# Graph layer with edge means, linear attention and top-two expert routing

A Trainium2 kernel in raw Bass, and a series of changes to it. Each change is traced through the code, then its result is given.

The Pool queue adds edge rows into four DRAM tables with accumulating indirect DMAs, the sync queue loads them back into the `table_sb` views, and the vector queue sums them and divides by the counts before it raises `mean_ready`. The tensor queue transposes the means, the scalar queue copies them to `aggT`, and a `gnn` loop over the node tiles runs the two-layer network, the normalisation and the router on the tensor, scalar and vector queues. Routing goes in five batches: each batch's two copies of its rows, in `xl_all` and in a `second_rows` buffer laid over `same` or `edges`, are scattered to `routed`, and expert steps in six slots read them from there. All order between queues comes from counted semaphores. T is 25, since a view of T * 80 words must fit 2048, the last batch starts at 22 and the residual loop takes tiles in fives; NBK is then 7.

## The inputs

The reference program's inputs, by name, type and shape:

~~~text
x: float32 [3125, 256]
src: int32 [53125]
dst: int32 [53125]
edge_attr_64: float32 [53125, 64]
L0_gnn_u: float32 [64, 128]
L0_gnn_W1: float32 [448, 512]
L0_gnn_b1: float32 [512]
L0_gnn_W2: float32 [512, 256]
L0_gnn_b2: float32 [256]
L0_mix_Wqkv: float32 [768, 256]
L0_mix_bqkv: float32 [768]
L0_mix_Wproj: float32 [256, 256]
L0_mix_bproj: float32 [256]
L0_mix_temperature: float32 [1, 8, 1, 1]
L0_ffn_router_w: float32 [8, 256]
L0_ffn_w1: float32 [8, 256, 256]
L0_ffn_b1: float32 [8, 256]
L0_ffn_w2: float32 [8, 256, 256]
L0_ffn_b2: float32 [8, 256]
~~~

## The kernel

This version passes the check below. Parts that the changes do not touch are left out, as marked.

~~~python
import concourse.bass as bass
from concourse import mybir
from contextlib import ExitStack
fp32 = mybir.dt.float32
bf16 = mybir.dt.bfloat16
i32 = mybir.dt.int32
u32 = mybir.dt.uint32
ALU = mybir.AluOpType
ACT = mybir.ActivationFunctionType
AX = mybir.AxisListType
def gps_layer(nc, x, src_col, src_row, edge_attr, u_in, W1, b1, W2, b2, WqkvT, bqkv, WprojT, bproj, temperature,
              routerT, ew1, eb1, ew2, eb2, out):
    N, C = x.shape
    P = 125
    T = N // P
    EA = edge_attr.shape[1]
    ET = src_col.shape[1]
    CH = 16
    NCH = ET // CH
    G4 = 4
    NGR = ET // G4
    TW = 80
    TROWS = 3328
    SR = 16
    OR = 32
    PRE = 4
    XC = 5
    HID = W1.shape[1]
    MC = HID // 128
    KC = C // 128
    H = temperature.shape[0]
    D = C // H
    E = ew1.shape[0]
    OFF = 16
    QC = OFF * D // 128
    LF = 16 + D + 1
    VE = D + 1
    VW = 64
    SB = 6
    REG = N + 128
    NS = 2 * N // 128 + E
    BATCHES = ((0, 6), (6, 12), (12, 17), (17, 22), (22, T))
    XF = C + 2
    F = EA + 1
    BPB = 4
    NBK = (T - 1) // BPB + 1
    BANK = 512
    LN_EPS = 1e-5
    EPS2 = 1e-24
    SC = float(D) ** 0.25
# ... lines 51 to 53 left out
    with ctx:
        def sb(name, shape, dt=fp32):
            return ctx.enter_context(nc.sbuf_tensor(name, shape, dt))
        def sem(name):
            return ctx.enter_context(nc.semaphore(name))
        tables = [nc.dram_tensor(f"edge_sums{k}", (TROWS, TW), fp32, kind="Internal").ap() for k in range(G4)]
        hpre_dram = nc.dram_tensor("hpre_rows", (T * 128, MC * P), fp32, kind="Internal").ap()
        routed = nc.dram_tensor("routed_rows", (E * REG + 128, XF), fp32, kind="Internal").ap()
        youts = nc.dram_tensor("expert_outputs", (2 * N, C), fp32, kind="Internal").ap()
# ... lines 63 to 85 left out
        NBR = 4 + 2 * E
# ... lines 87 to 110 left out
        def carve(shape, dt=fp32, parts=None, at=None):
            n = 1
            for s in shape[1:]:
                n *= s
            words = (n + 1) // 2 if dt == bf16 else n
            o = r1_off[0] if at is None else at
            if at is None:
                r1_off[0] += words
            assert o + words <= 16500, o + words
            v = r1[0:shape[0], o:o + words]
            if dt != fp32:
                v = v.bitcast(dt)
                if dt == bf16:
                    v = v[:, 0:n]
            if len(shape) == 3:
                v = v.rearrange("p (a b) -> p a b", a=shape[1])
            elif len(shape) == 4:
                v = v.rearrange("p (a b c) -> p a b c", a=shape[1], b=shape[2])
            elif len(shape) == 5:
                v = v.rearrange("p (a b c d) -> p a b c d", a=shape[1], b=shape[2], c=shape[3])
            return v
# ... lines 132 to 177 left out
        chosen = carve([P, 2, T, E])
        both = carve([P, E * most])
        upto = carve([P, E * most])
        picked = carve([P, 2, most, E])
        rows_f = carve([P, 2, most])
        keeps = {n_: carve([P, E * n_]) for n_ in sorted({t1 - t0 for t0, t1 in BATCHES})}
        carry = carve([P, E])
        runner = carve([P, T])
        red = carve([P, T])
        second_rows = (same[:, :, :].rearrange("p r c -> p (r c)"), edges[:, :, :, :].rearrange("p h c f -> p (h c f)"))
        second_rows = [w[:, 0:most * XF].rearrange("p (t f) -> p t f", t=most) for w in second_rows]
        e_n = carve([128, E])
        e_i = carve([128, E], i32)
        e_pad = carve([128, E])
        e_end = carve([128, E])
        past = carve([128, NS, E])
        pasts = carve([128, NS, E])
        exp_f = carve([128, NS])
        row_f = carve([128, NS])
# ... lines 197 to 203 left out
        FT = 5
        rank8 = sb("rank8", [P, E])
        NW = E * KC * C
# ... lines 207 to 216 left out
        ps = ctx.enter_context(nc.psum_tensor("ps", [128, 8 * BANK], fp32))
        def bank(b, parts=128, a=0, z=BANK):
            return ps[0:parts, b * BANK + a:b * BANK + z]
# ... lines 220 to 286 left out
        NJ = H + 2
# ... lines 288 to 342 left out
        PARTS = ((0, 112), (112, P))
        def wait(eng, s, n):
            if not (isinstance(n, int) and n <= 0):
                eng.wait_ge(s, n)
        def hold(eng, s, n):
            if isinstance(n, int):
                wait(eng, s, n)
            else:
                eng.wait_ge(s, n)
                eng.sem_inc(gate)
        def tiles(body, behind, between=()):
            between = dict(between)
            for t in range(T + behind):
                if t in between:
                    between[t]()
                body(t, t % 2, t // 2)
        def table_sb(k):
            w = (srow[:, 0, :].bitcast(fp32), srow[:, 1, :].bitcast(fp32), same[:, :, :].rearrange("p r c -> p (r c)"),
                 edges[:, :, :, :].rearrange("p h c f -> p (h c f)"))[k]
            return w[0:P, 0:T * TW].rearrange("p (t f) -> p t f", t=T)
        def edge_sum(j):
            return j // CH, j // CH % 2, j % CH
        def before1(t):
            return PRE + (3 * min(t, T) + 1) // 2
        def before2(t):
            return before1(T) + min(NGR - before1(T), -(-(NGR - before1(T)) * min(t, T) // (T - 1)))
        def pass1_groups(t):
            return list(range(before1(t), before1(t + 1))) if t < T else []
        def pass2_groups(t):
            return list(range(before2(t), before2(t + 1))) if t < T else []
        def dedup_at(g):
            if g < PRE:
                return g % 2, 250
            if g < before1(T):
                return 0, 250
            return 5, 0
        def q_home(u):
            return bank((0, 6)[u], P, 0, C)
        def outputs_of(g):
            if g < 2:
                at_ = (srow[:, :, :].rearrange("p h c -> p (h c)").bitcast(fp32), sums[:, :, :].rearrange("p r f -> p (r f)"))[g]
                return at_[0:P, 0:2 * FT * C].rearrange("p (a t c) -> p a t c", a=2, t=FT)
            w = 2 * FT * C
            return r2t[0:P, (g - 2) * w:(g - 1) * w].rearrange("p (a t c) -> p a t c", a=2, t=FT)
        def step_at(st, d):
            s, h, nth = st
            return s + d, (h + d) % SB, nth + (h + d) // SB
        def steps(eng, body, lo, ahead):
            n = (NS - ahead - lo) // SB
            body([(s, s % SB, s // SB) for s in range(lo)])
            with eng.Fori(0, n) as i:
                body([(i * SB + (lo + k), (lo + k) % SB, i + (lo + k) // SB) for k in range(SB)])
            body([(s, s % SB, s // SB) for s in range(lo + n * SB, NS + 2)])
        def some(st):
            return not isinstance(st[0], int) or 0 <= st[0] < NS
        def inside(t):
            return not isinstance(t, int) or 0 <= t < T
        def overlapped(v, u, h0, nh, off):
            w = v[:, u, h0:h0 + nh, off:]
            return bass.AP(w.tensor, w.offset, [w.ap[0], [2 * D, nh], [1, OFF - off], [1, D]])
        def split(t, j):
            return t * (NJ // 2) + (j // 2 + 1)
        @block.sync
        def _(sp):
            def load_rows(c):
                wait(sp, same_ready, CH * (c - 1))
                sp.dma_start(srow[:, c % 2, :], src_row[c * CH:(c + 1) * CH, :].rearrange("c p -> (c p)")
                             .rearrange("(a n) -> a n", a=1).to_broadcast([128, CH * 128])).then_inc(srow_loaded[c % 2], 16)
            def load_edges(c):
                wait(sp, dedup_ps, CH // G4 * (c - 1))
                sp.dma_start(edges[:, c % 2, :, 0:EA], edge_attr.rearrange("(p j) f -> p j f", p=128)[:, c * CH:(c + 1) * CH, :]
                             ).then_inc(edges_loaded[c % 2], 16)
# ... lines 415 to 422 left out
            def load_x(c):
                for a, z in PARTS:
                    sp.dma_start(x_res[a:z, c * XC:(c + 1) * XC, :], xv[a:z, c * XC:(c + 1) * XC, :]).then_inc(x_loaded[c], 16)
            def load_late(dst, s, slow=False):
                sp.dma_start(dst, s, allow_slow_non_contiguous=slow).then_inc(w_loaded, 16)
# ... lines 428 to 455 left out
            for k in range(G4):
                sp.wait_ge(added[k], 16 * NGR)
                for a, z in PARTS:
                    sp.dma_start(table_sb(k)[a:z], tables[k][0:N, :].rearrange("(p t) f -> p t f", p=P)[a:z]).then_inc(tables_back[k], 16)
            hv = hpre_dram.rearrange("(t p) c -> t p c", p=128)
            def load_hpre(t, u, k):
                if not inside(t):
                    return
                wait(sp, hsum_ready, t - 1)
                sp.dma_start(hpre2[:, u, :], hv[bass.ds(t, 1), :, :].rearrange("a p c -> (a p) c")).then_inc(hpre_back[u], 16)
            sp.wait_ge(x1_ready, T)
            sp.wait_ge(hpre_stored[0], 16 * (T // 2 + 1))
            sp.wait_ge(hpre_stored[1], 16 * (T // 2))
            load_hpre(0, 0, 0)
            load_hpre(1, 1, 0)
            for k in range(KC):
                for dst, w in ((ew1_s, ew1), (ew2_s, ew2)):
                    sp.dma_start(dst[:, k, :].rearrange("p (e n) -> p e n", e=E),
                                 w.rearrange("e (k p) n -> k p e n", p=128)[k]).then_inc(ew_loaded, 16)
            sp.wait_ge(consts, 19)
            sp.dma_start(routed[E * REG:E * REG + 128, :], pad_rows[:, :]).then_inc(spare_filled, 16)
            for t in (2, 3):
                load_hpre(t, t % 2, 0)
            for t in range(4, T):
                load_hpre(t, t % 2, 0)
            sp.wait_ge(pads_ready, 1)
            for e in range(E):
                row = sp.value_load(pad_row[0:1, e:e + 1], min_val=0, max_val=E * REG - 128)
                sp.dma_start(routed[bass.ds(row, 128), :], pad_rows[:, :]).then_inc(pads_put, 16)
            sp.wait_ge(table_ready, 1)
            for c in range(2):
                sp.wait_ge(routed_rows[c], 16 * T)
            sp.wait_ge(spare_filled, 16)
            sp.wait_ge(pads_put, 16 * E)
            def load_steps(sts):
                for s, h, nth in filter(some, sts):
                    row = sp.value_load(row_i[0:1, bass.ds(s, 1)], min_val=0, max_val=E * REG)
                    wait(sp, ys_ready, s - (SB - 1))
                    wait(sp, idx_ready, s - (SB - 1))
                    sp.dma_start(xs[:, h, :], routed[bass.ds(row, 128), :]).then_inc(xs_loaded[h], 16)
            steps(sp, load_steps, SB, 0)
            for h in range(SB):
# ... lines 498 to 510 left out
        def _(pool):
            n = [0]
            def iota(v, pattern, cm=0):
                pool.iota(v, pattern, base=0, channel_multiplier=cm,
                          allow_small_or_imprecise_dtypes=True).then_inc(consts, 1)
            pool.memset(edges[:, :, :, EA:F], 1.0).then_inc(edges_one, 1)
            pool.memset(zeros[:, :], 0.0).then_inc(consts, 1)
            pool.iota(spare_row[:, :], [[0, 1]], base=N, channel_multiplier=1,
                      allow_small_or_imprecise_dtypes=True).then_inc(consts, 1)
            pool.memset(below[:, :], 1.0).then_inc(consts, 1)
            pool.memset(ones[:, :], 1.0).then_inc(consts, 1)
            pool.memset(ident[:, :], 0.0).then_inc(consts, 1)
            pool.memset(upper[:, :], -1.0).then_inc(consts, 1)
            pool.iota(rank8[:, :], [[-1, E]], base=E, channel_multiplier=0,
# ... lines 525 to 527 left out
            iota(step_row[:, :], [[128, NS]])
            pool.memset(pad_rows[:, 0:C + 1], 0.0).then_inc(consts, 1)
            pool.memset(bias_more[:, :], 0.0).then_inc(bias_zeroed, 1)
            pool.iota(pad_rows[:, C + 1:XF], [[0, 1]], base=2 * N, channel_multiplier=1,
# ... lines 532 to 552 left out
            def pool_link(ins):
                n[0] += 1
                ins.then_inc(pool_step, 1)
                pool.wait_ge(pool_step, n[0])
# ... lines 557 to 563 left out
            for g in range(NGR):
                if g % (CH // G4) == 0:
                    pool.wait_ge(addr_ready, g // (CH // G4) + 1)
                pool.wait_ge(sums_ready, g + 1)
                for k in range(G4):
                    j = g * G4 + k
                    if g == 0:
                        pool.wait_ge(tables_zeroed[k], 16)
                    wait(pool, added[k], 16 * g)
                    pool.indirect_dma_start(out=tables[k], out_offset=bass.IndirectOffsetOnAxis(ap=addr[:, j:j + 1], axis=0),
                                            in_=sums[:, j % OR, :], in_offset=None, compute_op=ALU.add).then_inc(added[k], 16)
            pool.wait_ge(x1_ready, T)
            pool.memset(aggT[EA:EA + 1, :], 1.0).then_inc(agg_one, 1)
            pool.wait_ge(hpre_stored[0], 16 * (T // 2 + 1))
            pool.wait_ge(hpre_stored[1], 16 * (T // 2))
            pool.memset(xl_all[96:128, :, :], 0.0).then_inc(rows_clear, 1)
            pool.wait_ge(mean_ready, 1)
            for b in range(2):
                pool.memset(second_rows[b][96:128, :, :], 0.0).then_inc(rows_clear, 1)
            for b, (t0, t1) in enumerate(BATCHES):
                pool.wait_ge(meta_ready, b + 1)
                pool.wait_ge(second_kept, t1)
                for c in range(2):
                    for t in range(t0, t1):
                        rows = xl_all[:, t, :] if c == 0 else second_rows[b % 2][:, t - t0, :]
                        pool.indirect_dma_start(out=routed,
                                                out_offset=bass.IndirectOffsetOnAxis(ap=row_idx[:, c, t:t + 1], axis=0),
                                                in_=rows, in_offset=None, bounds_check=E * REG + 127,
                                                oob_is_err=False).then_inc(routed_rows[c], 16)
            for g in range(T // FT):
                xv = x_res[:, g * FT:(g + 1) * FT, :]
                pool.tensor_tensor(xv, xv, xl_all[0:P, g * FT:(g + 1) * FT, 0:C], ALU.add).then_inc(residual, 1)
            def scatter_outputs(sts):
                for s, h, nth in filter(some, sts):
                    hold(pool, ys_ready, s + 1)
                    hold(pool, idx_ready, s + 1)
                    pool.indirect_dma_start(out=youts, out_offset=bass.IndirectOffsetOnAxis(ap=y_idx[:, h:h + 1], axis=0),
                                            in_=ys[:, h, :], in_offset=None, bounds_check=2 * N - 1, oob_is_err=False).then_inc(ys_stored[h], 16)
            steps(pool, scatter_outputs, SB, 0)
        @block.scalar
        def _(act):
            def load(dst, s, done):
                act.dma_start(dst, s).then_inc(done, 16)
# ... lines 607 to 616 left out
            def sums_copy(g):
                b, c0 = dedup_at(g)
                act.wait_ge(dedup_ps, g + 1)
                wait(act, added[G4 - 1], 16 * (g - OR // G4 + 2))
                r0 = g % (OR // G4) * G4
                act.activation(sums[:, r0:r0 + G4, 0:F], bank(b, 128, c0, c0 + G4 * F).rearrange("p (k f) -> p k f", k=G4),
                               ACT.Copy).then_inc(sums_ready, 1)
            def x_sums(c):
                act.wait_ge(x_loaded[c], 32)
                for t in range(c * XC, (c + 1) * XC):
                    act.activation(x_dev[:, t % XC, :], x_res[:, t, :], ACT.Copy, accum_out=x_sum[:, t:t + 1]).then_inc(x_stats, 1)
                act.wait_ge(x_stats, c * (2 * XC + 2) + XC)
                here = slice(c * XC, (c + 1) * XC)
                act.activation(neg_mean[:, here], x_sum[:, here], ACT.Copy, scale=-1.0 / C).then_inc(x_stats, 1)
            def x_squares(c):
                here = slice(c * XC, (c + 1) * XC)
# ... lines 633 to 636 left out
                act.wait_ge(x_stats, c * (2 * XC + 2) + 2 * XC + 1)
                act.activation(rstd[:, here], rstd[:, here], ACT.Copy, scale=1.0 / C, bias=LN_EPS).then_inc(x_stats, 1)
                act.wait_ge(x_stats, (c + 1) * (2 * XC + 2))
                act.activation(rstd[:, here], rstd[:, here], ACT.Sqrt).then_inc(std_ready, 1)
# ... lines 641 to 649 left out
            def xT_copy(t, u):
                if not inside(t):
                    return
                wait(act, xT_ps, t + 1)
                wait(act, kv_ps, t - 1)
                act.activation(xT[:, u, :, :], bank(0, 128, 0, KC * P).rearrange("p (k c) -> p k c", k=KC),
                               ACT.Copy).then_inc(xT_ready, 1)
            def pass1(t, u, k):
                if inside(t):
# ... lines 659 to 662 left out
                    act.activation(kdup[:, u, :, :].rearrange("p h (a d) -> p h a d", a=2),
                                   bank(1 + u, P, 0, C).rearrange("p (h d) -> p h d", h=H).unsqueeze(2)
                                   .to_broadcast([P, H, 2, D]), ACT.Copy).then_inc(kdup_ready, 1)
                    wait(act, m_added, t - 1)
                    act.activation(vn[:, u, :, 0:D], bank(1 + u, P, C, 2 * C).rearrange("p (h d) -> p h d", h=H),
                                   ACT.Copy, scale=1.0 / N).then_inc(vn_ready, 1)
                    act.activation(phi[:, u, :, 0, :], bank(1 + u, P, 0, C).rearrange("p (h d) -> p h d", h=H),
                                   ACT.Square).then_inc(ksq_ready, 1)
                    hold(act, xT_ready, t + 1)
                    act.activation(xT_all[:, :, bass.ds(t * P, P)], xT[:, u, :, :], ACT.Copy).then_inc(xT_kept, 1)
                    xT_copy(t + 1, 1 - u)
                    for g in gs[1:]:
# ... lines 675 to 685 left out
            def q_square(t, u):
                if not inside(t):
                    return
                wait(act, q_ps, t + 1)
                wait(act, qssq_ready, t - 1)
                act.activation(sqs[:, u, :], q_home(u), ACT.Square).then_inc(qsq_ready, 1)
            def q_root(t, u):
                if not inside(t):
                    return
                wait(act, qinv_ready, t + 1)
                act.activation(rr[:, u, :], r2[:, u, :], ACT.Sqrt).then_inc(qroot_ready, 1)
            def attn_copy(t, u):
                if not inside(t):
                    return
                wait(act, attnT_ps, t + 1)
                act.activation(attnT[:, u, :, :], bank(7, 128, 0, KC * P).rearrange("p (k c) -> p k c", k=KC),
                               ACT.Copy).then_inc(attnT_ready, 1)
            def pass2(t, u, k):
                if inside(t):
                    for j in range(NJ):
                        rows = 2 * LF if j == H else 128
                        if j < NJ - 1:
                            wait(act, grp_ps[j % 2], split(t, j))
                            wait(act, y_added, t * (H // 2 + 1) + max(j // 2 - 1, 0))
                            act.activation(phT[0:rows, j // 2 % 2 * 2 + j % 2, :], bank(1 + j % 2, rows, 0, QC * P),
                                           ACT.Copy).then_inc(grp_ready[j % 2], 1)
                        else:
                            wait(act, grp_ps[j % 2], split(t, j))
                            wait(act, hpre_stored[u], k * 16)
                            act.activation(hpre[:, u, :], bank(1 + j % 2, 128, 0, MC * P), ACT.Copy).then_inc(grp_ready[j % 2], 1)
                            hold(act, grp_ready[j % 2], split(t, j))
                            act.dma_start(hpre_dram[bass.ds(t * 128, 128), :], hpre[:, u, :]).then_inc(hpre_stored[u], 16)
                        for g in pass2_groups(t)[{5: 0, 7: 1, 8: 2}.get(j, NGR):][:1]:
                            sums_copy(g)
# ... lines 720 to 722 left out
                            q_root(t + 2, u)
                        if j == 5:
                            attn_copy(t - 1, 1 - u)
                else:
                    attn_copy(t - 1, 1 - u)
            for t in range(2):
                q_square(t, t)
                q_root(t, t)
            tiles(pass2, 2)
            for b in range(NBK):
                nb = min(BPB, T - b * BPB) * P
                act.wait_ge(aggT_ps, b + 1)
                act.activation(aggT[0:EA, b * BPB * P:b * BPB * P + nb], bank((0, 7, 5, 6)[b % 4], EA, 0, nb),
                               ACT.Copy).then_inc(aggT_ready, 1)
            def relu(t, u):
                if not inside(t):
                    return
                wait(act, hsum_ready, t + 1)
                act.activation(hs[:, u, :], hs[:, u, :], ACT.Relu).then_inc(hs_ready, 1)
            def sd(t, u):
                if not inside(t):
                    return
                wait(act, var2_ready, t + 1)
                act.activation(sd2[:, u, :], mv2[:, u, 1:2], ACT.Sqrt, bias=eps_col[:, 0:1]).then_inc(sd2_ready, 1)
            def tok_copy(t, u):
                if not inside(t):
                    return
                wait(act, tok_ps, t + 1)
                wait(act, lg_ps, t - 1)
                act.activation(tokr[:, u, :], bank(5, 128, 0, KC * P), ACT.Copy).then_inc(tokr_ready, 1)
                b = next(b for b, (t0, t1) in enumerate(BATCHES) if t < t1)
                if t == 0:
                    act.wait_ge(rows_clear, 3)
                if t == BATCHES[b][0] and b >= 2:
                    act.wait_ge(routed_rows[1], 16 * BATCHES[b - 2][1])
                wait(act, xl_ready, t + 1)
                act.activation(second_rows[b % 2][0:P, t - BATCHES[b][0], 0:C], xl_all[0:P, t, 0:C], ACT.Copy).then_inc(second_kept, 1)
            def gnn(t, u, k):
                relu(t, u)
                sd(t - 1, 1 - u)
                tok_copy(t - 3, 1 - u)
            def exps(b):
                t0, t1 = BATCHES[b]
                act.wait_ge(sh_ready, 2 * b + 2)
                act.activation(runner[:, t0:t1], runner[:, t0:t1], ACT.Exp).then_inc(ex_ready, 1)
            tiles(gnn, 4, [(t1 + 6, lambda b=b: exps(b)) for b, (t0, t1) in enumerate(BATCHES[:-1])])
            exps(len(BATCHES) - 1)
            def xsT_copy(st):
                if not some(st):
                    return
                s, h, nth = st
                wait(act, xs_ps, s + 1)
                wait(act, eh_ps, s - 1)
                act.activation(xsT[:, h % 2, :], bank(h % 2, 128, 0, C), ACT.Copy).then_inc(xsT_ready, 1)
            def gelu(st):
                if not some(st):
                    return
# ... lines 780 to 786 left out
            def expert_steps(sts):
                for st in sts:
                    xsT_copy(step_at(st, 2))
                    gelu(step_at(st, 1))
# ... lines 791 to 808 left out
        def _(pe):
            mm = pe.matmul
            def dedup(g):
                b, c0 = dedup_at(g)
                c, h, _ = edge_sum(g * G4)
                pe.wait_ge(edges_loaded[h], 16 * (c // 2 + 1))
                pe.wait_ge(same_ready, (g + 1) * G4)
                wait(pe, sums_ready, g - 1 if g < PRE else g)
                for k in range(G4):
                    j = g * G4 + k
# ... lines 819 to 829 left out
            def xT_of(t, u):
# ... lines 831 to 833 left out
                wait(pe, xT_ready, t)
                wait(pe, sums_ready, before1(t - 1) + 1 if t else PRE)
                for k in range(KC):
                    m = pe.transpose(bank(0, 128, k * P, (k + 1) * P), xn[:, u, k * 128:(k + 1) * 128], ident[0:P, 0:P])
                m.then_inc(xT_ps, 1)
            def project(dst, xt, c0, width):
                for k in range(KC):
                    mm(dst, lhsT=xt[:, k, :], rhs=wqkv[:, k, c0:c0 + width], start=(k == 0), stop=False)
                return mm(dst, lhsT=ones3[:, :], rhs=bias3[:, c0 // C:(c0 + width) // C, :].rearrange("p a c -> p (a c)"), start=False, stop=True)
# ... lines 843 to 877 left out
            def queries(t, u):
                if not inside(t):
                    return
                wait(pe, xr_ready, t + 1)
                if t < 2:
                    wait(pe, sums_ready, before1(T))
                wait(pe, qphi_ready[1], t - 1)
                wait(pe, qlin_ready, t - 1)
                project(q_home(u), xT[:, u], 0, C).then_inc(q_ps, 1)
# ... lines 887 to 926 left out
                def y(h):
                    a = VW * (h % 2)
                    return ps[a:a + VW, (3 + u) * BANK + (h // 2) * P:(3 + u) * BANK + (h // 2 + 1) * P]
# ... lines 930 to 970 left out
                    def sums_of(k):
                        if len(pass2_groups(t)) > k:
                            wait(pe, attn_ready, t)
                            dedup(pass2_groups(t)[k])
# ... lines 975 to 994 left out
                    group(t, u, 9)
                    outputs(t, u, 4)
                else:
                    y_T(t - 1, 1 - u)
                    attn_T(t - 1, 1 - u)
                    proj(t - 1, 1 - u)
            queries(1, 1)
            tiles(pass2, 2)
            pe.wait_ge(x1_ready, T)
            pe.wait_ge(mean_ready, 1)
            for b in range(NBK):
                wait(pe, aggT_ready, b - 3)
                for t in range(b * BPB, min((b + 1) * BPB, T)):
                    m = pe.transpose(bank((0, 7, 5, 6)[b % 4], EA, t % BPB * P, (t % BPB + 1) * P), table_sb(0)[:, t, 0:EA], ident[0:P, 0:P])
                m.then_inc(aggT_ps, 1)
            pe.wait_ge(aggT_ready, NBK)
            pe.wait_ge(agg_one, 1)
            def ha(t, u):
                if not inside(t):
                    return
                wait(pe, hsum_ready, t - 1)
                for m in range(MC):
                    z = mm(bank(1 + u, 128, m * P, (m + 1) * P), lhsT=w1a[:, m * 128:(m + 1) * 128], rhs=aggT[:, bass.ds(t * P, P)],
                           start=True, stop=True)
                z.then_inc(ha_ps, 1)
            def layer2(t, u):
                if not inside(t):
                    return
                wait(pe, hs_ready, t + 1)
                wait(pe, x2_ready, t - 1)
# ... lines 1025 to 1036 left out
            def router(t, u):
# ... lines 1038 to 1043 left out
                m.then_inc(lg_ps, 1)
            def gnn(t, u, k):
                ha(t, u)
                layer2(t - 1, 1 - u)
                tok_T(t - 3, 1 - u)
                router(t - 4, u)
            def ranks(b):
                t0, t1 = BATCHES[b]
                n_ = t1 - t0
                pe.wait_ge(mask_ready, b + 1)
                here = bank(0, P, 0, n_ * E)
                mm(here, lhsT=upper[:, :], rhs=both[:, 0:E * n_].rearrange("p (e t) -> p t e", e=E), start=True, stop=False)
                mm(here, lhsT=ones[0:P, 0:P], rhs=upto[:, 0:E * n_].rearrange("p (e t) -> p t e", e=E), start=False, stop=False)
                mm(here, lhsT=ones[0:P, 0:P], rhs=carry.unsqueeze(1).to_broadcast([P, n_, E]), start=False, stop=True
                   ).then_inc(ranks_ps, 1)
            tiles(gnn, 4, [(t1 + 6, lambda b=b: ranks(b)) for b, (t0, t1) in enumerate(BATCHES[:-1])])
            ranks(len(BATCHES) - 1)
            pe.wait_ge(carry_ready, 1)
            mm(bank(7, 128, 0, E), lhsT=ones[0:P, :], rhs=carry, start=True, stop=True).then_inc(totals_ps, 1)
            pe.wait_ge(table_ready, 1)
            pe.wait_ge(ew_loaded, 16 * 2 * KC)
            def xs_T(st):
                if not some(st):
                    return
                s, h, nth = st
                wait(pe, xs_loaded[h], nth * 16 + 16)
                wait(pe, xsT_ready, s - 1)
# ... lines 1071 to 1073 left out
            def layer(dst, xt, w, bias_row, col):
                for k in range(KC):
                    mm(dst, lhsT=xt[:, k * 128:(k + 1) * 128], rhs=w[:, k, bass.ds(col, C)], start=(k == 0), stop=False)
                return mm(dst, lhsT=ones3w[:, :], rhs=bias3[:, bias_row:bias_row + E, :].rearrange("p e c -> p (e c)")[:, bass.ds(col, C)],
                          start=False, stop=True)
            def expert_of(st):
                return pe.value_load(exp_i[0:1, bass.ds(st[0], 1)], min_val=0, max_val=(E - 1) * C) if some(st) else None
# ... lines 1081 to 1092 left out
            def output(st, col):
                if not some(st):
                    return
                s, h, nth = st
                wait(pe, hT_ready, s + 1)
                hold(pe, ys_ready, s - 1)
                layer(bank(6 + h % 2, 128, 0, C), hT[:, h % 2, :], ew2_s, 4 + E, col).then_inc(ey_ps, 1)
            def expert_steps(sts):
                cols = [expert_of(step_at(sts[0], -1)), expert_of(sts[0])]
                for st in sts:
                    xs_T(step_at(st, 2))
                    cols.append(expert_of(step_at(st, 1)))
                    hidden(step_at(st, 1))
                    output(step_at(st, -1), cols[-3])
# ... lines 1107 to 1111 left out
        def _(v):
            n = [0]
            def link(ins):
                n[0] += 1
                ins.then_inc(dve_step, 1)
                v.wait_ge(dve_step, n[0])
            v.memset(zero_rows, 0.0).then_inc(zero_ready, 1)
            v.memset(sums[:, :, F:TW], 0.0).then_inc(sums_zeroed, 1)
            v.wait_ge(src_loaded, 16)
            v.wait_ge(consts, 14)
# ... lines 1122 to 1124 left out
            def compare(g):
# ... lines 1126 to 1128 left out
                v.wait_ge(srow_loaded[h], 16 * (c // 2 + 1))
                wait(v, dedup_ps, g - SR // G4 + 1)
                for j in range(g * G4, (g + 1) * G4):
                    v.scalar_tensor_tensor(same[:, j % SR, :], srow[:, h, j % CH * 128:(j % CH + 1) * 128], src_f[:, j:j + 1],
# ... lines 1133 to 1147 left out
            def x_scales(c):
                v.wait_ge(std_ready, c + 1)
                here = slice(c * XC, (c + 1) * XC)
                v.reciprocal(rstd[:, here], rstd[:, here]).then_inc(rstd_ready, 1)
# ... lines 1152 to 1159 left out
            def heads(ap, w):
                return ap.rearrange("p (h d) -> p h d", h=H) if w is None else ap.unsqueeze(2).to_broadcast([P, H, w])
# ... lines 1162 to 1193 left out
            def xr(t, u):
                if not inside(t):
                    return
                hold(v, q_ps, t - 1)
                v.tensor_copy(xT[:, u, :, :], xT_all[:, :, bass.ds(t * P, P)]).then_inc(xr_ready, 1)
# ... lines 1199 to 1228 left out
            def pairs(t, u):
                if not inside(t):
                    return
                wait(v, qlin_ready, t + 1)
                v.tensor_tensor(last[:, u, :, 0:16], last[:, u, :, 16:32], last[:, u, :, 32:48], ALU.mult).then_inc(qlast_ready, 1)
            def x1(t, u):
                if not inside(t):
                    return
                wait(v, proj_ps, t + 1)
                xv = x_res[:, bass.ds(t, 1), :].rearrange("p a c -> p (a c)")
                v.tensor_tensor(xv, bank(7, P, 256, 256 + C), xv, ALU.add).then_inc(x1_ready, 1)
            def yT_copy(t, u):
                if not inside(t):
                    return
                wait(v, y_added, (t + 1) * (H // 2 + 1))
                wait(v, y_ps, t)
                v.tensor_copy(yT[:, :], bank(3 + u, 128, 0, (H // 2) * P)).then_inc(yT_ready, 1)
            def normalise(t, u):
# ... lines 1247 to 1251 left out
                wait(v, attnT_ps, t - 1)
                v.tensor_tensor(heads(attn[:, u, :], None), yv[:, :, 0:D], heads(ry[:, u, :], D), ALU.mult).then_inc(attn_ready, 1)
            def pass2(t, u, k):
                products(t + 1, 1 - u, 0)
# ... lines 1256 to 1286 left out
                            ALU.mult).then_inc(m_ready, 1)
            products(0, 0, 1)
            pairs(0, 0)
            norm_a(1, 1)
            norm_b(1, 1)
            xr(2, 0)
            v.wait_ge(brow_ps, 1)
            v.tensor_tensor(w1a[EA:EA + 1, :], ps[EA:EA + 1, 7 * BANK:7 * BANK + HID], w1a[EA:EA + 1, :], ALU.add).then_inc(brow_read, 1)
            tiles(pass2, 2)
            acc = table_sb(0)
            v.wait_ge(tables_back[0], 32)
            for k in range(1, G4):
                v.wait_ge(tables_back[k], 32)
                link(v.tensor_tensor(acc[:, :, 0:F], acc[:, :, 0:F], table_sb(k)[:, :, 0:F], ALU.add))
            link(v.tensor_scalar(cmax, acc[:, :, EA], 1.0, None, ALU.max))
            link(v.reciprocal(cinv, cmax))
            v.tensor_tensor(acc[:, :, 0:EA], acc[:, :, 0:EA], cinv.unsqueeze(2).to_broadcast([P, T, EA]), ALU.mult).then_inc(mean_ready, 1)
            def hsum(t, u, k):
                if not inside(t):
                    return
                wait(v, ha_ps, t + 1)
                wait(v, hpre_back[u], k * 16 + 16)
                wait(v, gnn_ps, t - 1)
                v.tensor_tensor(hs[:, u, :], bank(1 + u, 128, 0, MC * P), hpre2[:, u, :], ALU.add).then_inc(hsum_ready, 1)
            def x2_of(t, u):
                if not inside(t):
                    return
                wait(v, gnn_ps, t + 1)
                v.tensor_tensor(x_res[:, t, :], bank(3 + u, P, 0, C), x_res[:, t, :], ALU.add).then_inc(x2_ready, 1)
                wait(v, x2_ready, t + 1)
                link(v.bn_stats(st2[:, u, :], x_res[:, t, :]))
                wait(v, sd2_ready, t - 1)
                v.bn_aggr(mv2[:, u, :], st2[:, u, :]).then_inc(var2_ready, 1)
            def xl_of(t, u):
# ... lines 1321 to 1323 left out
                if t == 0:
                    v.wait_ge(rows_clear, 1)
                link(v.reciprocal(rs2[:, u, :], sd2[:, u, :]))
                v.tensor_scalar(xl_all[0:P, t, 0:C], x_res[:, t, :], mv2[:, u, 0:1], rs2[:, u, :], ALU.subtract, ALU.mult).then_inc(xl_ready, 1)
            def lg_of(t, u):
                if not inside(t):
                    return
                hold(v, lg_ps, t + 1)
                v.tensor_copy(lg[:, bass.ds(t, 1), :].rearrange("p a c -> p (a c)"), bank(6, P, 0, E)).then_inc(lg_ready, 1)
            def gnn(t, u, k):
                hsum(t, u, k)
                x2_of(t - 1, 1 - u)
                xl_of(t - 2, u)
                lg_of(t - 4, u)
            def wide(a):
                return a.unsqueeze(2).to_broadcast([P, a.shape[1], E])
# ... lines 1340 to 1347 left out
            def first_of(z_, k_, r_, out_, n_):
                link(v.scalar_tensor_tensor(k_, z_, 0.0, rank8[:, :].unsqueeze(1).to_broadcast([P, n_, E]),
                                            ALU.is_equal, ALU.mult))
                link(v.tensor_reduce(r_, k_, AX.X, ALU.max))
                link(v.tensor_tensor(out_, k_, wide(r_), ALU.is_equal))
            def follow(b):
# ... lines 1354 to 1357 left out
                link(v.scalar_tensor_tensor(w_, one, -1e30, z_, ALU.mult, ALU.add))
                v.tensor_reduce(runner[:, t0:t1], w_, AX.X, ALU.max).then_inc(sh_ready, 1)
                v.wait_ge(sh_ready, 2 * b + 1)
                link(v.tensor_tensor(w_, w_, wide(runner[:, t0:t1]), ALU.subtract))
                v.sem_inc(sh_ready)
                first_of(w_, k_, r_, two, n_)
                link(v.tensor_tensor(both[:, 0:E * n_].rearrange("p (e t) -> p e t", e=E), one.rearrange("p t e -> p e t"), two.rearrange("p t e -> p e t"), ALU.add))
                v.tensor_tensor_scan(upto[:, 0:E * n_], keeps[n_], both[:, 0:E * n_], 0.0, ALU.mult, ALU.add).then_inc(mask_ready, 1)
            def weights(b):
                t0, t1 = BATCHES[b]
                r_ = red[:, 0:t1 - t0]
                v.wait_ge(ex_ready, b + 1)
                link(v.tensor_scalar(r_, runner[:, t0:t1], 1.0, 1e-12, ALU.add, ALU.max))
                if b >= 2:
                    v.wait_ge(routed_rows[1], 16 * BATCHES[b - 2][1])
                twin = second_rows[b % 2][0:P, 0:t1 - t0, :]
                link(v.reciprocal(r_, r_))
                v.tensor_copy(xl_all[0:P, t0:t1, C], r_)
                v.tensor_copy(xl_all[0:P, t0:t1, C + 1], dst_row[:, t0:t1])
                v.tensor_tensor(twin[:, :, C], runner[:, t0:t1], r_, ALU.mult)
                v.tensor_scalar(twin[:, :, C + 1], dst_row[:, t0:t1], float(N), None, ALU.add)
            def place(b):
                t0, t1 = BATCHES[b]
                n_ = t1 - t0
                pk = picked[:, :, 0:n_, :]
# ... lines 1383 to 1387 left out
                v.wait_ge(meta_ready, b + 1)
                v.tensor_tensor(carry, carry, upto[:, 0:E * n_].rearrange("p (e t) -> p e t", e=E)[:, :, n_ - 1], ALU.add).then_inc(carried, 1)
                v.wait_ge(carried, b + 1)
            link(v.memset(eps_col, LN_EPS))
            for keep in keeps.values():
                link(v.memset(keep, 1.0))
                link(v.memset(keep.rearrange("p (e t) -> p e t", e=E)[:, :, 0:1], 0.0))
            link(v.tensor_scalar(carry, reg_start[0:P, :], ident[0:P, 0:1], None, ALU.mult))
            v.memset(row_idx[:, :, :], 1 << 20).then_inc(idx_clear, 1)
            v.wait_ge(idx_clear, 1)
            between = []
            for b, (t0, t1) in enumerate(BATCHES[:-1]):
                between += [(t1 + 4, lead, b), (t1 + 5, follow, b), (t1 + 6, weights, b), (min(t1 + 7, T + 3), place, b)]
            def routing(at):
                for when, part, b in between:
                    if when == at:
                        part(b)
            tiles(gnn, 4, [(at, lambda at=at: routing(at)) for at in range(T + 4)])
            last_b = len(BATCHES) - 1
            lead(last_b)
# ... lines 1408 to 1411 left out
            v.wait_ge(totals_ps, 1)
            v.tensor_copy(pad_row[:, :], bank(7, 1, 0, E)).then_inc(pads_ready, 1)
            link(v.tensor_tensor(e_n, bank(7, 128, 0, E), reg_start[:, :], ALU.subtract))
            link(v.tensor_scalar(e_i, e_n, 127.0, None, ALU.add))
# ... lines 1416 to 1434 left out
            def w1_copy(st):
# ... lines 1436 to 1439 left out
                wait(v, eh_ps, s - 1)
                v.tensor_copy(w1_now[:, h % 2, :, :], ew1_s[:, :, bass.ds(col, C)]).then_inc(w1_copied, 1)
            def output_rows(st):
                if not some(st):
# ... lines 1444 to 1448 left out
            def weigh(st):
# ... lines 1450 to 1453 left out
                wait(v, ys_stored[h], nth * 16)
                v.tensor_scalar(ys[:, h, :], bank(6 + h % 2, 128, 0, C), xs[:, h, C:C + 1], None, ALU.mult).then_inc(ys_ready, 1)
            def expert_steps(sts):
                for st in sts:
                    w1_copy(step_at(st, 2))
                    output_rows(st)
                    weigh(step_at(st, -1))
# ... lines 1461 to 1471 left out
def kernel(**inputs):
# ... lines 1473 to 1491 left out
    for name, a in laid:
        a = _np.ascontiguousarray(a)
        arrays[f"in_{name}"] = a
        args.append(nc.dram_tensor(f"in_{name}", a.shape, _mybir.dt.from_np(a.dtype), kind="ExternalInput").ap())
    args.append(nc.dram_tensor("out_x", f["x"].shape, _mybir.dt.float32, kind="ExternalOutput").ap())
# ... lines 1497 to 1500 left out
~~~

## The check

Each version is built for the chip and then run in the instruction-level simulator with its race detector on. The run must end, and the outputs must be finite and agree with the reference within bounds. A version can fail by a data race (a PSUM bank conflict among them), a semaphore race, a deadlock, NaN or inf, wrong values, a read of memory that it has not written, or a refusal by the build. The simulator fills memory that was never written with NaN and refuses most reads of bytes that still belong to an earlier tile.

## Change 1, to the kernel above

~~~diff
--- before.py
+++ after.py
@@ -576,16 +576,16 @@
             pool.memset(aggT[EA:EA + 1, :], 1.0).then_inc(agg_one, 1)
             pool.wait_ge(hpre_stored[0], 16 * (T // 2 + 1))
             pool.wait_ge(hpre_stored[1], 16 * (T // 2))
+            pool.wait_ge(mean_ready, 1)
             pool.memset(xl_all[96:128, :, :], 0.0).then_inc(rows_clear, 1)
-            pool.wait_ge(mean_ready, 1)
-            for b in range(2):
+            for b in range(len(second_rows)):
                 pool.memset(second_rows[b][96:128, :, :], 0.0).then_inc(rows_clear, 1)
             for b, (t0, t1) in enumerate(BATCHES):
                 pool.wait_ge(meta_ready, b + 1)
                 pool.wait_ge(second_kept, t1)
                 for c in range(2):
                     for t in range(t0, t1):
-                        rows = xl_all[:, t, :] if c == 0 else second_rows[b % 2][:, t - t0, :]
+                        rows = xl_all[:, t, :] if c == 0 else second_rows[b % len(second_rows)][:, t - t0, :]
                         pool.indirect_dma_start(out=routed,
                                                 out_offset=bass.IndirectOffsetOnAxis(ap=row_idx[:, c, t:t + 1], axis=0),
                                                 in_=rows, in_offset=None, bounds_check=E * REG + 127,
~~~

The change moves the Pool queue's `mean_ready` wait ahead of the `xl_all` memset and writes `len(second_rows)` for the literal 2 in the clearing loop and the row scatter. Two things are to be checked: whether `mean_ready` can be reached without any increment of `rows_clear`, and whether the order and total of the `rows_clear` increments match the waits in `xl_of` and `tok_copy`.

The vector queue raises `mean_ready` with its last multiply on `acc`, after `tables_back` has stood at 32 for each of the four tables. Each 32 comes from two sync loads of 16, issued once `added[k]` holds 16 * NGR, and the Pool queue posts those scatters above the moved line. The waits on `rows_clear` stand in `xl_of` and `tok_copy`, both called from `gnn`, which follows the mean on the vector queue and the `aggT` copies on the scalar queue. The mean therefore needs none of the memsets, and no circle closes.

`second_rows` has two entries, so the loop makes two memsets, and with `xl_all` still first the total is 3. All three cover partitions 96 to 127, and the Trainium skill's TensorE page calls each Pool core strict FIFO, so the first increment belongs to `xl_all`. That serves `v.wait_ge(rows_clear, 1)`, and `act.wait_ge(rows_clear, 3)` covers all three. Both `hpre_stored` waits still precede `xl_all`, `mean_ready` still precedes `same` and `edges`, and the scatter's modulus is still 2.

Verdict: it passes the check.

Result: the version passed the check.

## Change 2, to the kernel above

~~~diff
--- before.py
+++ after.py
@@ -357,8 +357,8 @@
                     between[t]()
                 body(t, t % 2, t // 2)
         def table_sb(k):
-            w = (srow[:, 0, :].bitcast(fp32), srow[:, 1, :].bitcast(fp32), same[:, :, :].rearrange("p r c -> p (r c)"),
-                 edges[:, :, :, :].rearrange("p h c f -> p (h c f)"))[k]
+            w = (same[:, :, :].rearrange("p r c -> p (r c)"), edges[:, :, :, :].rearrange("p h c f -> p (h c f)"),
+                 srow[:, 0, :].bitcast(fp32), srow[:, 1, :].bitcast(fp32))[k]
             return w[0:P, 0:T * TW].rearrange("p (t f) -> p t f", t=T)
         def edge_sum(j):
             return j // CH, j // CH % 2, j % CH
@@ -729,11 +729,13 @@
                 q_square(t, t)
                 q_root(t, t)
             tiles(pass2, 2)
-            for b in range(NBK):
+            def aggT_copy(b):
                 nb = min(BPB, T - b * BPB) * P
                 act.wait_ge(aggT_ps, b + 1)
-                act.activation(aggT[0:EA, b * BPB * P:b * BPB * P + nb], bank((0, 7, 5, 6)[b % 4], EA, 0, nb),
+                act.activation(aggT[0:EA, b * BPB * P:b * BPB * P + nb], bank((0, 7)[b % 2], EA, 0, nb),
                                ACT.Copy).then_inc(aggT_ready, 1)
+            aggT_copy(0)
+            aggT_copy(1)
             def relu(t, u):
                 if not inside(t):
                     return
@@ -765,7 +767,8 @@
                 t0, t1 = BATCHES[b]
                 act.wait_ge(sh_ready, 2 * b + 2)
                 act.activation(runner[:, t0:t1], runner[:, t0:t1], ACT.Exp).then_inc(ex_ready, 1)
-            tiles(gnn, 4, [(t1 + 6, lambda b=b: exps(b)) for b, (t0, t1) in enumerate(BATCHES[:-1])])
+            tiles(gnn, 4, [(2 * b - 1, lambda b=b: aggT_copy(b)) for b in range(2, NBK)]
+                  + [(t1 + 6, lambda b=b: exps(b)) for b, (t0, t1) in enumerate(BATCHES[:-1])])
             exps(len(BATCHES) - 1)
             def xsT_copy(st):
                 if not some(st):
@@ -1001,17 +1004,19 @@
             queries(1, 1)
             tiles(pass2, 2)
             pe.wait_ge(x1_ready, T)
-            pe.wait_ge(mean_ready, 1)
-            for b in range(NBK):
-                wait(pe, aggT_ready, b - 3)
+            def agg_T(b):
+                pe.wait_ge(mean_ready, b + 1)
+                wait(pe, aggT_ready, b - 1)
                 for t in range(b * BPB, min((b + 1) * BPB, T)):
-                    m = pe.transpose(bank((0, 7, 5, 6)[b % 4], EA, t % BPB * P, (t % BPB + 1) * P), table_sb(0)[:, t, 0:EA], ident[0:P, 0:P])
+                    m = pe.transpose(bank((0, 7)[b % 2], EA, t % BPB * P, (t % BPB + 1) * P), table_sb(G4 - 2)[:, t, 0:EA], ident[0:P, 0:P])
                 m.then_inc(aggT_ps, 1)
-            pe.wait_ge(aggT_ready, NBK)
+            agg_T(0)
+            agg_T(1)
             pe.wait_ge(agg_one, 1)
             def ha(t, u):
                 if not inside(t):
                     return
+                wait(pe, aggT_ready, t // BPB + 1)
                 wait(pe, hsum_ready, t - 1)
                 for m in range(MC):
                     z = mm(bank(1 + u, 128, m * P, (m + 1) * P), lhsT=w1a[:, m * 128:(m + 1) * 128], rhs=aggT[:, bass.ds(t * P, P)],
@@ -1056,7 +1061,8 @@
                 mm(here, lhsT=ones[0:P, 0:P], rhs=upto[:, 0:E * n_].rearrange("p (e t) -> p t e", e=E), start=False, stop=False)
                 mm(here, lhsT=ones[0:P, 0:P], rhs=carry.unsqueeze(1).to_broadcast([P, n_, E]), start=False, stop=True
                    ).then_inc(ranks_ps, 1)
-            tiles(gnn, 4, [(t1 + 6, lambda b=b: ranks(b)) for b, (t0, t1) in enumerate(BATCHES[:-1])])
+            tiles(gnn, 4, [(2 * b - 2, lambda b=b: agg_T(b)) for b in range(2, NBK)]
+                  + [(t1 + 6, lambda b=b: ranks(b)) for b, (t0, t1) in enumerate(BATCHES[:-1])])
             ranks(len(BATCHES) - 1)
             pe.wait_ge(carry_ready, 1)
             mm(bank(7, 128, 0, E), lhsT=ones[0:P, :], rhs=carry, start=True, stop=True).then_inc(totals_ps, 1)
@@ -1293,14 +1299,23 @@
             v.wait_ge(brow_ps, 1)
             v.tensor_tensor(w1a[EA:EA + 1, :], ps[EA:EA + 1, 7 * BANK:7 * BANK + HID], w1a[EA:EA + 1, :], ALU.add).then_inc(brow_read, 1)
             tiles(pass2, 2)
-            acc = table_sb(0)
-            v.wait_ge(tables_back[0], 32)
-            for k in range(1, G4):
+            acc = table_sb(G4 - 2)
+            first_two = table_sb(0)
+            for k in range(G4 - 2):
                 v.wait_ge(tables_back[k], 32)
-                link(v.tensor_tensor(acc[:, :, 0:F], acc[:, :, 0:F], table_sb(k)[:, :, 0:F], ALU.add))
-            link(v.tensor_scalar(cmax, acc[:, :, EA], 1.0, None, ALU.max))
-            link(v.reciprocal(cinv, cmax))
-            v.tensor_tensor(acc[:, :, 0:EA], acc[:, :, 0:EA], cinv.unsqueeze(2).to_broadcast([P, T, EA]), ALU.mult).then_inc(mean_ready, 1)
+            link(v.tensor_tensor(first_two[:, :, 0:F], first_two[:, :, 0:F], table_sb(1)[:, :, 0:F], ALU.add))
+            v.wait_ge(tables_back[G4 - 2], 32)
+            link(v.tensor_tensor(acc[:, :, 0:F], acc[:, :, 0:F], first_two[:, :, 0:F], ALU.add))
+            v.wait_ge(tables_back[G4 - 1], 32)
+            def mean_of(b):
+                a, z = b * BPB, min((b + 1) * BPB, T)
+                link(v.tensor_tensor(acc[:, a:z, 0:F], acc[:, a:z, 0:F], table_sb(G4 - 1)[:, a:z, 0:F], ALU.add))
+                link(v.tensor_scalar(cmax[:, a:z], acc[:, a:z, EA], 1.0, None, ALU.max))
+                link(v.reciprocal(cinv[:, a:z], cmax[:, a:z]))
+                v.tensor_tensor(acc[:, a:z, 0:EA], acc[:, a:z, 0:EA], cinv[:, a:z].unsqueeze(2).to_broadcast([P, z - a, EA]),
+                                ALU.mult).then_inc(mean_ready, 1)
+            mean_of(0)
+            mean_of(1)
             def hsum(t, u, k):
                 if not inside(t):
                     return
@@ -1395,7 +1410,7 @@
             link(v.tensor_scalar(carry, reg_start[0:P, :], ident[0:P, 0:1], None, ALU.mult))
             v.memset(row_idx[:, :, :], 1 << 20).then_inc(idx_clear, 1)
             v.wait_ge(idx_clear, 1)
-            between = []
+            between = [(2 * b - 3, mean_of, b) for b in range(2, NBK)]
             for b, (t0, t1) in enumerate(BATCHES[:-1]):
                 between += [(t1 + 4, lead, b), (t1 + 5, follow, b), (t1 + 6, weights, b), (min(t1 + 7, T + 3), place, b)]
             def routing(at):
~~~

The change reorders the buffers in `table_sb` and splits the mean, its transposes and the `aggT` copies into blocks, most issued inside the `gnn` loop on banks 0 and 7. Two things are to be checked: whether `ranks` writes bank 0 only after `aggT_copy` has read the last block there, and whether every access to `table_sb(0)` and `table_sb(1)` ends before `mean_ready` reaches 1.

Blocks 0, 2, 4 and 6 share bank 0 through `bank((0, 7)[b % 2], EA, 0, nb)`. `agg_T(6)` stands before the tensor queue's body 10 and `aggT_copy(6)` before the scalar queue's body 11. `ranks(0)` writes `bank(0, P, 0, n_ * E)` before tensor body 12, because the first batch ends at 6. The wait for all NBK copies ahead of the loop is gone. By then the tensor queue has awaited `aggT_ready` at 5 in `agg_T(6)` and 3 in `ha(11)`, `hs_ready` at 11 in `layer2(10)`, which `relu(10)` posts in scalar body 10, and `mask_ready`, which counts vector instructions. The seventh `aggT_ready` is asked for by `ha(24)`. Nothing here orders the matmul after copy 6.

`table_sb(0)` and `table_sb(1)` are now `same` and `edges`. Their sum and its addition into `acc` are both inside `link`, which waits for completion, and `mean_of(0)` follows, so that place holds.

In bank 0 both accesses start at partition 0, and the Trainium skill's PSUM page says the hardware does not arbitrate such a pair.

Verdict: it fails with a data race.

Result: the version failed with a data race.

~~~text
PsumBankConflict: PSUM bank conflict (core 0): PE WRITE(ps) and the earlier Activation READ(ps) both use PSUM bank 0, partitions 0-31, and nothing orders them: the earlier instruction is Activation instruction #721 and engine PE is only synchronized with Activation instructions through #719. Two engines may not access one 2048-byte PSUM bank within the same 32-partition quadrant at the same time, reads included and whether or not their bytes overlap (here partitions 0-63 on Activation and 0-124 on PE): the bank is one single-ported RAM per partition and the hardware does not arbitrate. On trn2 the NEFF runs to completion and NRT reports TRAINIUM_NC_ERROR_TYPE_PSUM_COLLISION (NRT_EXEC_COMPLETED_WITH_ERR, code 1004), a colliding read can return corrupted data and a colliding Activation or DVE write is mostly dropped; measured for every pairing of a PE write, an Activation read or write and a DVE read or write in one block, clean across quadrants and across banks. Order the two with a semaphore wait, or put them on different banks. (neuron-cc's scheduler fences such pairs, in a pass concourse does not run; Tile serializes the accesses to each PSUM bank.)
[cut]
~~~

## Change 3, to the kernel above

~~~diff
--- before.py
+++ after.py
@@ -473,13 +473,13 @@
                     sp.dma_start(dst[:, k, :].rearrange("p (e n) -> p e n", e=E),
                                  w.rearrange("e (k p) n -> k p e n", p=128)[k]).then_inc(ew_loaded, 16)
             sp.wait_ge(consts, 19)
-            sp.dma_start(routed[E * REG:E * REG + 128, :], pad_rows[:, :]).then_inc(spare_filled, 16)
+            sp.dma_start(routed[E * REG:E * REG + 128, :], pad_rows[:, :]).then_inc(pads_put, 16)
             for t in (2, 3):
                 load_hpre(t, t % 2, 0)
             for t in range(4, T):
                 load_hpre(t, t % 2, 0)
             sp.wait_ge(pads_ready, 1)
-            for e in range(E):
+            for e in range(0, E, 2):
                 row = sp.value_load(pad_row[0:1, e:e + 1], min_val=0, max_val=E * REG - 128)
                 sp.dma_start(routed[bass.ds(row, 128), :], pad_rows[:, :]).then_inc(pads_put, 16)
             sp.wait_ge(table_ready, 1)
@@ -729,11 +729,13 @@
                 q_square(t, t)
                 q_root(t, t)
             tiles(pass2, 2)
-            for b in range(NBK):
+            def aggT_copy(b):
                 nb = min(BPB, T - b * BPB) * P
                 act.wait_ge(aggT_ps, b + 1)
-                act.activation(aggT[0:EA, b * BPB * P:b * BPB * P + nb], bank((0, 7, 5, 6)[b % 4], EA, 0, nb),
+                act.activation(aggT[0:EA, b * BPB * P:b * BPB * P + nb], bank((0, 7)[b % 2], EA, 0, nb),
                                ACT.Copy).then_inc(aggT_ready, 1)
+            aggT_copy(0)
+            aggT_copy(1)
             def relu(t, u):
                 if not inside(t):
                     return
@@ -765,7 +767,8 @@
                 t0, t1 = BATCHES[b]
                 act.wait_ge(sh_ready, 2 * b + 2)
                 act.activation(runner[:, t0:t1], runner[:, t0:t1], ACT.Exp).then_inc(ex_ready, 1)
-            tiles(gnn, 4, [(t1 + 6, lambda b=b: exps(b)) for b, (t0, t1) in enumerate(BATCHES[:-1])])
+            tiles(gnn, 4, [(2 * b - 1, lambda b=b: aggT_copy(b)) for b in range(2, NBK)]
+                  + [(t1 + 6, lambda b=b: exps(b)) for b, (t0, t1) in enumerate(BATCHES[:-1])])
             exps(len(BATCHES) - 1)
             def xsT_copy(st):
                 if not some(st):
@@ -1001,17 +1004,19 @@
             queries(1, 1)
             tiles(pass2, 2)
             pe.wait_ge(x1_ready, T)
-            pe.wait_ge(mean_ready, 1)
-            for b in range(NBK):
-                wait(pe, aggT_ready, b - 3)
+            def agg_T(b):
+                pe.wait_ge(mean_ready, b + 1)
+                wait(pe, aggT_ready, b - 1)
                 for t in range(b * BPB, min((b + 1) * BPB, T)):
-                    m = pe.transpose(bank((0, 7, 5, 6)[b % 4], EA, t % BPB * P, (t % BPB + 1) * P), table_sb(0)[:, t, 0:EA], ident[0:P, 0:P])
+                    m = pe.transpose(bank((0, 7)[b % 2], EA, t % BPB * P, (t % BPB + 1) * P), table_sb(G4 - 2)[:, t, 0:EA], ident[0:P, 0:P])
                 m.then_inc(aggT_ps, 1)
-            pe.wait_ge(aggT_ready, NBK)
+            agg_T(0)
+            agg_T(1)
             pe.wait_ge(agg_one, 1)
             def ha(t, u):
                 if not inside(t):
                     return
+                wait(pe, aggT_ready, t // BPB + 1)
                 wait(pe, hsum_ready, t - 1)
                 for m in range(MC):
                     z = mm(bank(1 + u, 128, m * P, (m + 1) * P), lhsT=w1a[:, m * 128:(m + 1) * 128], rhs=aggT[:, bass.ds(t * P, P)],
@@ -1056,7 +1061,8 @@
                 mm(here, lhsT=ones[0:P, 0:P], rhs=upto[:, 0:E * n_].rearrange("p (e t) -> p t e", e=E), start=False, stop=False)
                 mm(here, lhsT=ones[0:P, 0:P], rhs=carry.unsqueeze(1).to_broadcast([P, n_, E]), start=False, stop=True
                    ).then_inc(ranks_ps, 1)
-            tiles(gnn, 4, [(t1 + 6, lambda b=b: ranks(b)) for b, (t0, t1) in enumerate(BATCHES[:-1])])
+            tiles(gnn, 4, [(2 * b - 2, lambda b=b: agg_T(b)) for b in range(2, NBK)]
+                  + [(t1 + 6, lambda b=b: ranks(b)) for b, (t0, t1) in enumerate(BATCHES[:-1])])
             ranks(len(BATCHES) - 1)
             pe.wait_ge(carry_ready, 1)
             mm(bank(7, 128, 0, E), lhsT=ones[0:P, :], rhs=carry, start=True, stop=True).then_inc(totals_ps, 1)
@@ -1293,14 +1299,23 @@
             v.wait_ge(brow_ps, 1)
             v.tensor_tensor(w1a[EA:EA + 1, :], ps[EA:EA + 1, 7 * BANK:7 * BANK + HID], w1a[EA:EA + 1, :], ALU.add).then_inc(brow_read, 1)
             tiles(pass2, 2)
-            acc = table_sb(0)
-            v.wait_ge(tables_back[0], 32)
-            for k in range(1, G4):
+            acc = table_sb(G4 - 2)
+            first_two = table_sb(0)
+            for k in range(G4 - 2):
                 v.wait_ge(tables_back[k], 32)
-                link(v.tensor_tensor(acc[:, :, 0:F], acc[:, :, 0:F], table_sb(k)[:, :, 0:F], ALU.add))
-            link(v.tensor_scalar(cmax, acc[:, :, EA], 1.0, None, ALU.max))
-            link(v.reciprocal(cinv, cmax))
-            v.tensor_tensor(acc[:, :, 0:EA], acc[:, :, 0:EA], cinv.unsqueeze(2).to_broadcast([P, T, EA]), ALU.mult).then_inc(mean_ready, 1)
+            link(v.tensor_tensor(first_two[:, :, 0:F], first_two[:, :, 0:F], table_sb(1)[:, :, 0:F], ALU.add))
+            v.wait_ge(tables_back[G4 - 2], 32)
+            link(v.tensor_tensor(acc[:, :, 0:F], acc[:, :, 0:F], first_two[:, :, 0:F], ALU.add))
+            v.wait_ge(tables_back[G4 - 1], 32)
+            def mean_of(b):
+                a, z = b * BPB, min((b + 1) * BPB, T)
+                link(v.tensor_tensor(acc[:, a:z, 0:F], acc[:, a:z, 0:F], table_sb(G4 - 1)[:, a:z, 0:F], ALU.add))
+                link(v.tensor_scalar(cmax[:, a:z], acc[:, a:z, EA], 1.0, None, ALU.max))
+                link(v.reciprocal(cinv[:, a:z], cmax[:, a:z]))
+                v.tensor_tensor(acc[:, a:z, 0:EA], acc[:, a:z, 0:EA], cinv[:, a:z].unsqueeze(2).to_broadcast([P, z - a, EA]),
+                                ALU.mult).then_inc(mean_ready, 1)
+            mean_of(0)
+            mean_of(1)
             def hsum(t, u, k):
                 if not inside(t):
                     return
@@ -1395,7 +1410,7 @@
             link(v.tensor_scalar(carry, reg_start[0:P, :], ident[0:P, 0:1], None, ALU.mult))
             v.memset(row_idx[:, :, :], 1 << 20).then_inc(idx_clear, 1)
             v.wait_ge(idx_clear, 1)
-            between = []
+            between = [(2 * b - 3, mean_of, b) for b in range(2, NBK)]
             for b, (t0, t1) in enumerate(BATCHES[:-1]):
                 between += [(t1 + 4, lead, b), (t1 + 5, follow, b), (t1 + 6, weights, b), (min(t1 + 7, T + 3), place, b)]
             def routing(at):
~~~

The change signals the spare-row fill on `pads_put`, limits the sync queue's pad writes to even experts, and splits the mean, transposes and `aggT` copies into blocks. Two things are to be checked: whether the increments of `spare_filled` and `pads_put` reach the counts the sync queue awaits, and whether `table_sb(2)` and `table_sb(3)` stay intact for later blocks after `mean_ready` reaches 1.

The spare-row fill now posts on `pads_put`, so `sp.wait_ge(spare_filled, 16)` loses its source, and the even-expert loop brings `pads_put` only 16 per even expert towards 16 * E. Both waits stand behind the sync queue's waits for `routed_rows`, whose scatters follow the memsets on the Pool queue. These shortfalls come later than what follows.

`table_sb` is unchanged: entry 2 is `same` and entry 3 is `edges`, the buffers under `second_rows`. `acc` becomes `table_sb(G4 - 2)`, which is `same`, and `agg_T` transposes its 125 partitions. `mean_of(0)` raises `mean_ready` to 1 with only tiles 0 to 3 finished. That count releases `agg_T(0)` on the tensor queue and also `pool.memset(second_rows[b][96:128, :, :], 0.0)`, which for b = 0 zeroes `same` from column 0, where tile 0 lies.

The memset waits for no transpose and for no later mean block, so zeros can replace means on partitions 96 to 124 before they are read. `ranks(0)` also shares bank 0 with block 6 unguarded, but stands at loop body 12, well behind `agg_T(0)`.

Verdict: it fails with a data race.

Result: the version failed with a data race.

~~~text
RaceCondition: Single-core race (core 0)
WRITE(same) without proper synchronization with prior op READ(same) which is PE instruction #3264, but this WRITE is only synchronized with PE instructions through #3263.
Prior Instruction I-9592 :  PE Matmult wait:S[mean_ready]>=1 out=[dt.float32@ps_set:[[4096, 64], [1, 125]]] in=[dt.float32@ident_set:[[128, 125], [1, 125]], dt.float32@same_set:[[2048, 125], [1, 64]]] start_tensor_calc=True stop_tensor_calc=True is_transpose=True tile_size=(128, 64) tile_position=(0, 0) 
Current Instruction I-2466 :  PL Memset wait:S[mean_ready]>=1 out=[dt.float32@same_set+196608:[[2048, 32], [1, 1548]]] mode=Const constant=0  update:S[rows_clear]++1
~~~
